# A change to a kernel

A Trainium2 kernel in raw Bass. Each change is traced through the code before it is run; then its result is given, and at the end why.

## The inputs

From the reference program:

~~~python
kernel_name = 'mk_prb_d2_jaxref_r8_c2f5c0'
~~~

The reference program's inputs, by name, type and shape:

~~~text
L0_attn_x: float32 [4, 512, 256]
L0_attn_wq: float32 [256, 256]
L0_attn_bq: float32 [256]
L0_attn_wk: float32 [256, 256]
L0_attn_bk: float32 [256]
L0_attn_wv: float32 [256, 256]
L0_attn_bv: float32 [256]
L0_attn_wo: float32 [256, 256]
L0_attn_bo: float32 [256]
L0_ffn_router_weight: float32 [32, 256]
L0_ffn_e_bias: float32 [32]
L0_ffn_Wg: float32 [32, 176, 256]
L0_ffn_Wu: float32 [32, 176, 256]
L0_ffn_Wd: float32 [32, 256, 176]
L0_ffn_sWg: float32 [352, 256]
L0_ffn_sWu: float32 [352, 256]
L0_ffn_sWd: float32 [256, 352]
L1_attn_Wq: float32 [16, 256]
L1_attn_Wk: float32 [16, 256]
L1_attn_Wog: float32 [256, 256]
L1_attn_Wig: float32 [256, 256]
L1_attn_g_weight: float32 [256]
L1_ffn_gate_weight: float32 [8, 256]
L1_ffn_gate_w: float32 [8, 176, 256]
L1_ffn_up_w: float32 [8, 176, 256]
L1_ffn_down_w: float32 [8, 256, 176]
L1_ffn_sh_gate_w: float32 [352, 256]
L1_ffn_sh_up_w: float32 [352, 256]
L1_ffn_sh_down_w: float32 [256, 352]
~~~

## The kernel

This version passes the check below. Parts that the changes do not touch are left out, as marked.

~~~python
from contextlib import ExitStack
import numpy as np
import concourse.bass as bass
from concourse import mybir
F32 = mybir.dt.float32
F32R = mybir.dt.float32r
I32 = mybir.dt.int32
U32 = mybir.dt.uint32
ALU = mybir.AluOpType
ACT = mybir.ActivationFunctionType
AX_X = mybir.AxisListType.X
P = 128
D = 256
KD = D // P
BATCH, SEQ = 4, 512
T = BATCH * SEQ
BLK = 512
NBLK = T // BLK
NT = T // P
HT = NT // 2
HEAD = 16
NH = P // HEAD
LN_EPS = 1e-5
TINY = 1e-8
# ... lines 25 to 28 left out
SHARED = 2 * F0
SC = 3
FH = F0 // 2
PAIRS = HT * P * TOPK0
NB = PAIRS // P + E0 - 1
SLOTS = NB * P
XB_RING, WD_RING, YB_RING, YK_RING = 4, 3, 3, 6
FILL_ROWS = 5
FILLS = SLOTS // (P * FILL_ROWS)
SCATTERS = HT * TOPK0
FILL_DEPTH, SCATTER_DEPTH = 2, 4
W_EARLY = 13
W_CHUNKS = ((0, W_EARLY), (W_EARLY, 19), (19, 26), (26, E0))
W_PIECES = (1, 6, 7, 6)
EXPERT_BYTES = KD * 2 * F0 * 4
NB1 = HT * TOPK1 + E1 - 1
SLOTS1 = NB1 * P
SCATTERS1 = HT * TOPK1
CH = 32
NCH = SEQ // CH
GLA_SCALE = float(HEAD) ** -0.5
QUARTERS = 4
C_ID, C_HEADS, C_CAUSAL, C_NEGL, C_START = 0, P, 2 * P, 3 * P, 4 * P
C_TRI = C_START + SEQ
C_EPS = C_TRI + G1 * G1
C_HSEL = C_EPS + 1
C_THR = C_HSEL + NH
C_PIDX = C_THR + HT
C_ALL = C_PIDX + 1
V_BQ, V_GW, V_ROUTE0 = 0, 2, 4
V_ROUTE1 = V_ROUTE0 + KD * E0
V_ALL = V_ROUTE1 + KD * E1
R_BKV, R_BO, R_EB = 0, 2 * D, 3 * D
R_ALL = R_EB + E0
KVW = P + 2
SW = P + NH
STD_AT, WIDTH_AT, LOGITS_AT, ROUTE_AT = 0, 2, 6, 7
PLACE_AT = ROUTE_AT + 6
TABLE_AT = PLACE_AT + 2
KQ_AT, DECAY_AT, CHUNKS_AT = 0, 2, 8
MEAN_AT = CHUNKS_AT + NCH
OUT_AT = MEAN_AT + NBLK + 1
LAST_STEP = OUT_AT + 4 * NBLK
class Block:
    def __init__(self, layer, half, b, routed):
        self.layer, self.half, self.b, self.routed = layer, half, b, routed
        self.tile, self.part = HT * half + b // 2, b % 2
        self.g = self.n = self.before = self.added = 0
BLOCKS = [Block(0, _h, _b, True) for _h in range(2) for _b in range(NB)]
BLOCKS += [Block(1, 0, _b, False) for _b in range(2 * HT)] + [Block(1, 0, _b, True) for _b in range(NB1)]
BLOCKS += [Block(1, 1, _b, False) for _b in range(HT)] + [Block(1, 1, _b, True) for _b in range(NB1)]
BLOCKS += [Block(1, 1, _b, False) for _b in range(HT, 2 * HT)]
ROUTED = []
_added = 0
for _g, _k in enumerate(BLOCKS):
    _k.g, _k.n, _k.before, _k.added = _g, len(ROUTED), len(ROUTED), _added
    if _k.routed:
        ROUTED.append(_k)
    elif _k.part == 1:
        _added += 1
ALL_BLOCKS = len(BLOCKS)
LAYER0_BLOCKS = 2 * NB
SHARED1 = 2 * HT
GATHERS = 2 * SCATTERS + 2 * SCATTERS1
PREP_AT = (NB + 9 + SCATTERS * 4 // 5, LAYER0_BLOCKS + 3 + (SCATTERS - 1) * 2 // 5 + 1)
COMBINE_AT = {}
for _n in range(SCATTERS):
    COMBINE_AT.setdefault(NB + 8 + _n * 4 // 5, []).append(_n)
    COMBINE_AT.setdefault(LAYER0_BLOCKS + 3 + _n * 2 // 5, []).append(SCATTERS + _n)
for _n in range(SCATTERS1):
    COMBINE_AT.setdefault(PREP_AT[1] + TABLE_AT + 8 + _n * 2 // 3, []).append(2 * SCATTERS + _n)
    COMBINE_AT.setdefault(ALL_BLOCKS - HT + 3 + _n * 2 // 5, []).append(2 * SCATTERS + SCATTERS1 + _n)
RECUR_AT = PREP_AT[1] + LOGITS_AT + 2
END_AT = max(RECUR_AT + LAST_STEP, max(COMBINE_AT) + 1)
SLOT_SUMS_AT = (2, 9)
EXPERT_ROW_AT = (12, 14)
def needed(n):
    return n > 0
def build(nc, x_nat, w_attn, sh_gu, sh_dn, wgu0, wdn0, wgu1, wdn1, sh_gu1, sh_dn1, vecs, rows, consts, w_gla, out):
    with ExitStack() as ctx:
        def sem(name):
            return ctx.enter_context(nc.semaphore(name))
        def f(ap):
            return ap.bitcast(F32)
        banks = ctx.enter_context(nc.psum_tensor("banks", [P, 8, BLK], F32))
        bank = [banks[:, i, :] for i in range(8)]
        def region(start, limit):
            cursor = [start]
            def at(name, shape, dt=F32):
                size = 4
                for n in shape[1:]:
                    size *= n
                t = nc.alloc_sbuf_tensor_at(name, shape, dt, offset=cursor[0])
                cursor[0] += -(-size // 32) * 32
                assert cursor[0] <= limit, (name, cursor[0], limit)
                return t
            return at
        BASE, END = 4224, 229368 // 32 * 32
        XN_AT = BASE
        ACC_AT = XN_AT + 16384
        TOK_AT = ACC_AT + 16384
        W_AT = TOK_AT + 16384
        HI_AT = W_AT + E0 * EXPERT_BYTES
        SP_AT = HI_AT + 2 * 16384
        WD_AT = SP_AT + 14080
        YK_AT = WD_AT + WD_RING * 2 * D * 4
        SMALL_AT = YK_AT + YK_RING * D * 4
# ... lines 136 to 244 left out
        xg = [nc.dram_tensor(f"xg{h}", (SLOTS, D), F32).ap() for h in range(2)]
        yg = [nc.dram_tensor(f"yg{h}", (SLOTS, D), F32).ap() for h in range(2)]
        xg1 = [nc.dram_tensor(f"xg1{h}", (SLOTS1, D), F32).ap() for h in range(2)]
        yg1 = [nc.dram_tensor(f"yg1{h}", (SLOTS1, D), F32).ap() for h in range(2)]
# ... lines 249 to 317 left out
        y_done = sem("y_done")
        combined = sem("combined")
        var1_done = sem("var1_done")
        std1_done = sem("std1_done")
# ... lines 322 to 357 left out
        y1_tp = sem("y1_tp")
        y_turned = sem("y_turned")
        chain = sem("chain")
        pool_chain = sem("pool_chain")
        state_clear = sem("state_clear")
        block = ctx.enter_context(nc.Block())
        def blk(c):
            return slice(c * BLK, (c + 1) * BLK)
        def of_ring(n, s, size):
            return len(range(s, n, size))
        def whole(ap):
            return ap.rearrange("p a n -> p (a n)")
        @block.sync
        def _(sp):
            def tokens_in(c):
                sp.dma_start(acc[:, 4 * c:4 * c + 4, :], x_nat[blk(c), :].rearrange("(j p) d -> p j d", p=P))\
                    .then_inc(x_in[c], 16)
            def fill(h):
                rows_ = xg[h].rearrange("(n p r) d -> n p (r d)", p=P, r=FILL_ROWS)
                for n in range(FILLS * h, FILLS * (h + 1)):
                    s = n % FILL_DEPTH
                    if n >= FILL_DEPTH:
                        sp.wait_ge(fill_in[s], 16 * (n // FILL_DEPTH))
                    sp.dma_start(rows_[n - FILLS * h], zeros[:]).then_inc(fill_in[s], 16)
            def experts_in(first, last, c):
                sp.dma_start(wgu[:, first:last], wgu0[:, first:last]).then_inc(w_in[c], 16)
# ... lines 384 to 397 left out
            for h in range(2):
                for first in range(0, NB1, FILL_ROWS):
                    r = min(FILL_ROWS, NB1 - first)
                    sp.dma_start(xg1[h][first * P:(first + r) * P, :].rearrange("(p r) d -> p (r d)", r=r),
                                 zeros[:, 0:r * D]).then_inc(fill1_in, 16)
            def block_rows(k):
                x, y = (xg, xg1)[k.layer], k.n % XB_RING
                if k.b == 0 and k.layer == 0:
                    for s in range(SCATTER_DEPTH):
                        sp.wait_ge(scat_in[s], 16 * of_ring(SCATTERS * (k.half + 1), s, SCATTER_DEPTH))
                elif k.b == 0:
                    sp.wait_ge(scat1_in[k.half], 16 * SCATTERS1)
                if k.n >= XB_RING:
                    sp.wait_ge(x_tp, k.n - XB_RING + 1)
                sp.dma_start(xb[:, y, :], x[k.half][k.b * P:(k.b + 1) * P, :]).then_inc(xb_in[y], 16)
# ... lines 413 to 425 left out
            def block_out(k):
                y = (yg, yg1)[k.layer][k.half]
                sp.wait_ge(y_done, k.n + 1)
                sp.dma_start(y[k.b * P:(k.b + 1) * P, :], yb[:, k.n % YB_RING, :]).then_inc(y_st[k.n % YB_RING], 16)
# ... lines 430 to 437 left out
            sp.wait_ge(wk_done, 2)
            for g in range(ALL_BLOCKS + 1):
                if g >= 1 and BLOCKS[g - 1].routed:
                    block_out(BLOCKS[g - 1])
                if g + 2 < ALL_BLOCKS and BLOCKS[g + 2].routed:
                    down_weights(BLOCKS[g + 2])
                if g + 4 < ALL_BLOCKS and BLOCKS[g + 4].routed:
                    block_rows(BLOCKS[g + 4])
                if W_EARLY + g < E0:
# ... lines 447 to 456 left out
            for c in range(NBLK):
                sp.wait_ge(y_turned, 2 * c + 2)
                sp.wait_ge(combined, GATHERS if c >= 2 else GATHERS - SCATTERS1)
                sp.dma_start(out[blk(c), :].rearrange("(j p) d -> p j d", p=P), acc[:, 4 * c:4 * c + 4, :])\
                    .then_inc(stored, 16)
            sp.wait_ge(stored, 16 * NBLK)
        @block.gpsimd
        def _(pool):
# ... lines 465 to 482 left out
            def rows_out(h):
                pool.wait_ge(slots_done, h + 1)
                for s in range(FILL_DEPTH):
                    pool.wait_ge(fill_in[s], 16 * of_ring(FILLS * (h + 1), s, FILL_DEPTH))
                for i in range(SCATTERS):
                    t, k = HT * h + i // TOPK0, i % TOPK0
                    n = TOPK0 * t + k
# ... lines 490 to 492 left out
                    if h == 1:
                        pool.wait_ge(gu_mm, 1 + i)
                    elif i < SCATTERS // 2:
                        pool.wait_ge(sh_dn_mm, 5 + i // 3)
                    else:
                        pool.wait_ge(kv_mm, 1 + (i - SCATTERS // 2) // 2)
                    pool.indirect_dma_start(xg[h], bass.IndirectOffsetOnAxis(ap=slot_idx[:, t, k:k + 1], axis=0),
                                            tok[:, t, :], None).then_inc(scat_in[s], 16)
            def outputs_in(layer, h):
                per, y = (TOPK0, TOPK1)[layer], (yg, yg1)[layer][h]
                idx = (slot_idx, slot_idx1)[layer]
                done = NB * (h + 1) if layer == 0 else LAYER0_BLOCKS + NB1 * (h + 1)
                for s in range(YB_RING):
                    pool.wait_ge(y_st[s], 16 * of_ring(done, s, YB_RING))
                for i in range(HT * per):
                    n = HT * per * h + i + 2 * SCATTERS * layer
                    t, k = HT * h + i // per, i % per
                    if n >= YK_RING:
                        pool.wait_ge(combined, n - YK_RING + 1)
                    pool.indirect_dma_start(yk[:, n % YK_RING, :], None, y,
                                            bass.IndirectOffsetOnAxis(ap=idx[:, t, k:k + 1], axis=0))\
                        .then_inc(yk_in[n % YK_RING], 16)
            def rows_out1(h):
                pool.wait_ge(slots1_done, h + 1)
                pool.wait_ge(fill1_in, 16 * 2 * -(-NB1 // FILL_ROWS))
                for t in range(HT * h, HT * h + HT):
                    for k in range(TOPK1):
                        if h == 0:
                            pool.wait_ge(gu_mm, PREP_AT[0] + PLACE_AT + 3 + TOPK1 * t + k)
                        pool.indirect_dma_start(xg1[h], bass.IndirectOffsetOnAxis(ap=slot_idx1[:, t, k:k + 1], axis=0),
                                                tok[:, t, :], None).then_inc(scat1_in[h], 16)
# ... lines 524 to 542 left out
        def _(pe):
            eye = cst[:, C_ID:C_ID + P]
            everything = slice(None)
            def to_width(c, k):
                pe.wait_ge(nat_normed, c + 1)
                if c >= 1:
                    pe.wait_ge(normed, 2 * c + k - 1)
                for j in range(4):
                    mm = pe.transpose(bank[6 + k][:, j * P:(j + 1) * P],
                                      tok[:, 4 * c + j, k * P:(k + 1) * P], eye)
                mm.then_inc(width_tp, 1)
            def logits0(h):
                pe.wait_ge(rows_in, 32)
                pe.wait_ge(normed, 4 * h + 4)
                for t in range(HT):
                    for k in range(KD):
                        mm = pe.matmul(bank[7][:, t * E0:(t + 1) * E0],
                                       xn[:, k, (HT * h + t) * P:(HT * h + t + 1) * P],
                                       vec[:, V_ROUTE0 + k * E0:V_ROUTE0 + (k + 1) * E0], start=k == 0, stop=k == 1)
                mm.then_inc(logits_done, 1)
            def slot_sums(h):
# ... lines 564 to 569 left out
                pe.matmul(rank_, ones[:], upto[:].rearrange("p e t -> p t e"),
                          start=True, stop=False, skip_group_check=True)
                pe.matmul(rank_, cst[:, C_NEGL:C_NEGL + P], mask[:, h].rearrange("p e t -> p t e"),
                          start=False, stop=True, skip_group_check=True)
                pe.matmul(bank[7][:, D:D + E0], ones[:], upto[:, :, HT - 1],
                          start=True, stop=True, skip_group_check=True).then_inc(slot_mm, 1)
            def expert_row(h):
                pe.wait_ge(expert_done, h + 1)
                pe.matmul(bank[7][0:1, 3 * P:3 * P + NB], e_col[:, h, :], cst[:, C_ID:C_ID + NB],
                          start=True, stop=True, skip_group_check=True).then_inc(table_mm, 1)
            def shared_gate(t):
                if t == 0:
                    pe.wait_ge(shared_in, 32)
                if t >= 2:
                    pe.wait_ge(sh_silu, t - 1)
                for k in range(KD):
                    mm = pe.matmul(bank[2 * (t % 2)][:, 0:SHARED], xn[:, k, t * P:(t + 1) * P],
                                   shw[:, k, 0:SHARED], start=k == 0, stop=k == 1)
                mm.then_inc(sh_gate_mm, 1)
            def shared_up(t):
                if t >= 2:
                    pe.wait_ge(sh_hid, t - 1)
                for k in range(KD):
                    mm = pe.matmul(bank[2 * (t % 2) + 1][:, 0:SHARED], xn[:, k, t * P:(t + 1) * P],
                                   shw[:, k, SHARED:2 * SHARED], start=k == 0, stop=k == 1)
                mm.then_inc(sh_up_mm, 1)
            def shared_turn(t):
                pe.wait_ge(sh_hid, t + 1)
                if t >= 1:
                    pe.wait_ge(sh_turned, t)
                for c, at in enumerate((0, P, SHARED - P)):
                    mm = pe.transpose(bank[4][:, c * P:(c + 1) * P], sh_h[:, t % 2, at:at + P], eye)
                mm.then_inc(sh_tp, 1)
            def shared_down(t):
                pe.wait_ge(sh_turned, t + 1)
                if t >= 2:
                    pe.wait_ge(sh_added, t - 1)
                for c in range(SC):
                    mm = pe.matmul(bank[5 + t % 2][:, 0:D], sh_t[:, t % 2, c, :], shd[:, c, :],
                                   start=c == 0, stop=c == SC - 1, skip_group_check=True)
                mm.then_inc(sh_dn_mm, 1)
            pe.wait_ge(const_in, 16)
# ... lines 612 to 647 left out
            def query_product(b, m):
                if b >= 1:
                    pe.wait_ge(q_biased, 2 * (b - 1) + m + 1)
                for k in range(KD):
                    mm = pe.matmul(bank[2 + m][:], w0[:, k, m * P:(m + 1) * P], xn[:, k, blk(b)],
                                   start=k == 0, stop=k == 1)
                mm.then_inc(q_mm, 1)
            def state_product(b, hb):
                pe.wait_ge(kv_full, b + 1)
                if b >= 1:
                    pe.wait_ge(state_masked, 2 * b)
                for j in range(4):
                    mm = pe.matmul(bank[4][:, hb * KVW:hb * KVW + P + 1], kv[:, b % 2, j, hb, 0:P],
                                   kv[:, b % 2, j, 2 + hb, 0:P + 1], start=j == 0, stop=j == 3,
                                   skip_group_check=True)
                mm.then_inc(state_mm, 1)
            def ratio_product(t):
                b, j = divmod(t, 4)
                pe.wait_ge(state_masked, 2 * b + 2)
                pe.wait_ge(q_full, b + 1)
                if t >= 1:
                    pe.wait_ge(attn_nat, t)
                else:
                    pe.wait_ge(sh_added, NT)
                for hb in range(2):
                    mm = pe.matmul(bank[5][:, hb * SW:(hb + 1) * SW], qf[:, b % 2, hb, j * P:(j + 1) * P],
                                   state[:, hb, :], start=True, stop=True, skip_group_check=True)
                mm.then_inc(ratio_mm, 1)
            def attn_turn(b, k):
                pe.wait_ge(attn_nat, 4 * b + 4)
                if b >= 1:
                    pe.wait_ge(attn_turned, 2 * (b - 1) + k + 1)
                elif k == 0:
                    pe.wait_ge(table_done, 2)
                for j in range(4):
                    mm = pe.transpose(bank[6 + k][:, j * P:(j + 1) * P], a_nat[:, j, k * P:(k + 1) * P], eye)
                mm.then_inc(attn_tp, 1)
            def out_product(t):
                b, j = divmod(t, 4)
                pe.wait_ge(attn_turned, 2 * b + 2)
                if j < 2:
                    pe.wait_ge(kv_biased, min(4 * b + 8, NT))
                if t >= 2:
                    pe.wait_ge(attn_added, t - 1)
                for k in range(KD):
                    mm = pe.matmul(bank[j % 2][:, 0:D], at_[:, k, j * P:(j + 1) * P], w0[:, k, 3 * D:4 * D],
                                   start=k == 0, stop=k == 1)
                mm.then_inc(projected, 1)
            def block_turn(k):
                pe.wait_ge(xb_in[k.n % XB_RING], 16 * (k.n // XB_RING + 1))
                if k.n >= 1:
                    pe.wait_ge(xt_done, k.n)
                for c in range(KD):
                    mm = pe.transpose(bank[4][:, c * P:(c + 1) * P], xb[:, k.n % XB_RING, c * P:(c + 1) * P], eye)
                mm.then_inc(x_tp, 1)
            expert = [None, None]
            def block_expert(k):
                if k.layer == 0:
                    expert[k.g % 2] = pe.value_load(table[0:1, k.half, k.b:k.b + 1], min_val=0, max_val=E0 - 1)
                elif k.routed:
                    if k.b == 0:
                        pe.wait_ge(table1_done, k.half + 1)
                    expert[k.g % 2] = pe.value_load(table1[0:1, k.half, k.b:k.b + 1], min_val=0, max_val=E1 - 1)
# ... lines 711 to 738 left out
            def block_hidden_turn(k):
                pe.wait_ge(hid_done, k.g + 1)
                if k.g >= 1:
                    pe.wait_ge(ht_done, k.g)
                for c in range(2):
                    mm = pe.transpose(bank[6][0:FH, c * P:(c + 1) * P], hb_[:, k.g % 2, c * FH:(c + 1) * FH], eye)
                mm.then_inc(ht_tp, 1)
# ... lines 746 to 781 left out
            def prepare(h, n, end):
# ... lines 783 to 806 left out
                elif n == PLACE_AT:
                    pe.wait_ge(upto1_done, h + 1)
                    pe.matmul(side[:, 0:HT * E1], ones[:], upto1[:].rearrange("p e t -> p t e"),
                              start=True, stop=False, skip_group_check=True)
                    pe.matmul(side[:, 0:HT * E1], cst[:, C_NEGL:C_NEGL + P], mask1[:].rearrange("p e t -> p t e"),
                              start=False, stop=True, skip_group_check=True)
                    pe.matmul(side[:, P:P + E1], ones[:], upto1[:, :, HT - 1], start=True, stop=True,
                              skip_group_check=True).then_inc(slot1_mm, 1)
                elif n == TABLE_AT:
                    pe.wait_ge(expert1_done, h + 1)
                    pe.matmul(side[0:1, 2 * P:2 * P + NB1], e_col1[:, h, :], cst[:, C_ID:C_ID + NB1],
                              start=True, stop=True, skip_group_check=True).then_inc(table1_mm, 1)
            def recurrence_product(w):
                pe.wait_ge(normed1, 2 * QUARTERS)
                pe.wait_ge(kq_made, BATCH)
                for b in range(BATCH):
                    for k in range(KD):
                        mm = pe.matmul(bank[w][:], kq[:, k, w, b, :], xn[:, k, blk(b)],
                                       start=b == 0 and k == 0, stop=b == 3 and k == 1, skip_group_check=True)
                mm.then_inc(gla_kq_mm, 1)
            def chunk_front(i):
# ... lines 828 to 837 left out
                pe.matmul(bank[1][:, 0:P], k_bd[:, i].rearrange("p b s -> p (b s)"),
                          q_bd[:, i].rearrange("p b s -> p (b s)"), start=True, stop=True).then_inc(sc_mm, 1)
            def chunk_back(i):
                pe.wait_ge(v_done, i + 1)
                pe.matmul(bank[0][:, 0:D], ke[:, i % 2, :], v_nat[:, i % 2, :], start=True, stop=True,
                          skip_group_check=True).then_inc(upd_mm, 1)
                pe.wait_ge(sc_done, i + 1)
                for m in range(KD):
                    o = bank[1][:, m * P:(m + 1) * P]
                    pe.matmul(o, v_nat[:, i % 2, m * P:(m + 1) * P], sc[:, i % 2, :], start=True, stop=False,
                              skip_group_check=True)
                    mm = pe.matmul(o, s_st[:, i % 2, m * P:(m + 1) * P],
                                   q_bd[:, i].rearrange("p b s -> p (b s)"), start=False, stop=True,
                                   skip_group_check=True)
                mm.then_inc(o_mm, 1)
            def mean_square(c):
                pe.wait_ge(osq_done, c + 1)
                if c == 0:
                    pe.wait_ge(s_done, NCH)
                for t in range(4 * c, 4 * c + 4):
                    j = t % 4
                    for k in range(KD):
                        mm = pe.matmul(bank[0][:, t:t + P], square[:, c % 2, k, j * P:(j + 1) * P],
                                       mean_w[:], start=k == 0, stop=k == 1)
                mm.then_inc(ms_mm, 1)
            def gate_product(c, m):
# ... lines 864 to 868 left out
                for k in range(KD):
                    pe.matmul(bank[m][:], w1_raw[:, k, 2 * HEAD + D + m * P:2 * HEAD + D + (m + 1) * P],
                              xn[:, k, blk(c)], start=k == 0, stop=False, skip_group_check=True)
                for k in range(KD):
                    mm = pe.matmul(bank[m][:], w1_raw[:, k, 2 * HEAD + m * P:2 * HEAD + (m + 1) * P],
                                   o_t[:, k, blk(c)], start=False, stop=k == 1, skip_group_check=True)
                mm.then_inc(go_mm, 1)
            def output_turn(c, a):
                pe.wait_ge(y1_done, 2 * c + 2)
                if c or a:
                    pe.wait_ge(y_turned, 2 * c + a)
                else:
                    pe.wait_ge(table1_done, 2)
                for j in range(2):
                    for k in range(KD):
                        mm = pe.transpose(side[:, j * D + k * P:j * D + (k + 1) * P],
                                          square[:, c % 2, k, (2 * a + j) * P:(2 * a + j + 1) * P], eye)
                mm.then_inc(y1_tp, 1)
# ... lines 887 to 902 left out
            def steps(g, end):
                for h in range(2):
                    prepare(h, g - PREP_AT[h], end)
                recur(g - RECUR_AT, end)
            block_turn(BLOCKS[0])
            block_turn(BLOCKS[1])
# ... lines 909 to 912 left out
            for g in range(END_AT):
                nxt = BLOCKS[g + 1] if g + 1 < ALL_BLOCKS else None
                if nxt:
                    block_up(nxt, 0)
                if g < ALL_BLOCKS:
                    block_hidden_turn(BLOCKS[g])
                if nxt:
                    block_up(nxt, 1)
                if g + 2 < ALL_BLOCKS:
                    block_expert(BLOCKS[g + 2])
                if g + 2 < ALL_BLOCKS and BLOCKS[g + 2].routed:
                    block_turn(BLOCKS[g + 2])
                steps(g, 0)
                if g < ALL_BLOCKS:
                    block_down(BLOCKS[g])
                steps(g, 1)
        @block.scalar
        def _(act):
            v = nc.scalar
            eps = cst[:, C_EPS:C_EPS + 1]
            def norm_std(c):
                act.wait_ge(var_done, c + 1)
                v.activation(rstd[:, 4 * c:4 * c + 4], mean_var[:, 4 * c:4 * c + 4, 1], ACT.Sqrt, bias=eps)\
                    .then_inc(std_done, 1)
            def width_out(c):
                for k in range(KD):
                    act.wait_ge(width_tp, 2 * c + k + 1)
                    v.copy(xn[:, k, blk(c)], bank[6 + k]).then_inc(normed, 1)
            def scores(h):
                act.wait_ge(logits_done, h + 1)
                v.activation(score[:, HT * h:HT * h + HT].rearrange("p t e -> p (t e)"), bank[7][:, 0:HT * E0],
                             ACT.Sigmoid).then_inc(score_done, 1)
            def shared_silu(t):
                act.wait_ge(sh_gate_mm, t + 1)
                if t >= 2:
                    act.wait_ge(sh_hid, t - 1)
                v.activation(sh_s[:, t % 2, :], bank[2 * (t % 2)][:, 0:SHARED], ACT.Silu).then_inc(sh_silu, 1)
            def shared_turned(t):
                act.wait_ge(sh_tp, t + 1)
                if t >= 2:
                    act.wait_ge(sh_dn_mm, t - 1)
                v.copy(sh_t[:, t % 2].rearrange("p c n -> p (c n)"), bank[4][:, 0:SC * P]).then_inc(sh_turned, 1)
# ... lines 955 to 971 left out
            def kv_exp(b):
                act.wait_ge(kv_min, 4 * b + 4)
                e = kvx[:].rearrange("p j n -> p (j n)")
                v.activation(e, e, ACT.Exp).then_inc(kv_exped, 1)
            def query_bias(b, m):
                u = 2 * b + m
                act.wait_ge(q_mm, u + 1)
                if b >= 2:
                    act.wait_ge(ratio_mm, 4 * (b - 1))
                v.activation(qf[:, b % 2, m, :], bank[2 + m], ACT.Identity, bias=vec[:, V_BQ + m:V_BQ + m + 1])\
                    .then_inc(q_biased, 1)
            def query_exp(b):
                act.wait_ge(q_min, 2 * b + 2)
                e = qx[:].rearrange("p m n -> p (m n)")
                v.activation(e, e, ACT.Exp).then_inc(q_exped, 1)
            def attn_out(b, k):
                act.wait_ge(attn_tp, 2 * b + k + 1)
                if b >= 1:
                    act.wait_ge(projected, 4 * b)
                v.copy(at_[:, k, :], bank[6 + k]).then_inc(attn_turned, 1)
# ... lines 992 to 1000 left out
            def block_turned(k):
                act.wait_ge(x_tp, k.n + 1)
                if k.n >= 2:
                    act.wait_ge(gu_mm, ROUTED[k.n - 2].g + 1)
                v.copy(xt[:, k.n % 2].rearrange("p k n -> p (k n)"), bank[4][:, 0:D]).then_inc(xt_done, 1)
            def block_silu(k):
                act.wait_ge(gu_mm, k.g + 1)
                if k.g >= 2:
                    act.wait_ge(hid_done, k.g - 1)
                v.activation(sg[:, k.g % 2, :], bank[2 + k.g % 2][:, 0:F0], ACT.Silu).then_inc(sg_done, 1)
            def block_result(k):
                act.wait_ge(d_mm, k.g + 1)
                if k.n >= YB_RING:
                    act.wait_ge(y_st[k.n % YB_RING], 16 * (k.n // YB_RING))
                v.copy(yb[:, k.n % YB_RING, :], bank[7][:, 0:D]).then_inc(y_done, 1)
            def prepare(h, n, end):
# ... lines 1017 to 1019 left out
                if n == STD_AT:
                    act.wait_ge(var1_done, h + 1)
                    v.activation(rstd[:, tiles], mean_var[:, tiles, 1], ACT.Sqrt, bias=eps).then_inc(std1_done, 1)
                elif WIDTH_AT <= n < LOGITS_AT:
                    q = n - WIDTH_AT
                    act.wait_ge(width1_tp, QUARTERS * h + q + 1)
                    v.copy(xn[:, :, (8 * h + 2 * q) * P:(8 * h + 2 * q + 2) * P],
                           bank[5].rearrange("p (k n) -> p k n", k=KD)).then_inc(normed1, 1)
                elif n == ROUTE_AT:
                    act.wait_ge(score1_done, 1 + h)
                    v.activation(pick1[:, tiles], score1[:, tiles], ACT.Exp).then_inc(softmax_exp, 1)
            def chunk_act(i):
                act.wait_ge(v_tp, i + 1)
                if i >= 2:
                    act.wait_ge(o_mm, i - 1)
                v.copy(v_nat[:, i % 2, :], bank[0][:, 0:D])
                v.copy(ke[:, i % 2, :], bank[0][:, D:D + P]).then_inc(v_done, 1)
            def o_out(i):
                act.wait_ge(o_mm, i + 1)
                for m in range(KD):
                    cp = v.copy(o_t[:, m, :].rearrange("p (b c s) -> p c b s", b=BATCH, s=CH)[:, i],
                                bank[1][:, m * P:(m + 1) * P].rearrange("p (b s) -> p b s", b=BATCH))
                cp.then_inc(o_done, 1)
            def o_square(c):
                act.wait_ge(o_done, NCH)
                if c >= 2:
                    act.wait_ge(ms_mm, c - 1)
                v.activation(square[:, c % 2], o_t[:, :, blk(c)], ACT.Square).then_inc(osq_done, 1)
# ... lines 1048 to 1072 left out
            def steps(g, end):
                for h in range(2):
                    prepare(h, g - PREP_AT[h], end)
                recur(g - RECUR_AT, end)
            block_turned(BLOCKS[0])
            block_turned(BLOCKS[1])
            block_silu(BLOCKS[0])
            for g in range(END_AT):
                if g + 1 < ALL_BLOCKS:
                    block_silu(BLOCKS[g + 1])
                if g + 2 < ALL_BLOCKS and BLOCKS[g + 2].routed:
                    block_turned(BLOCKS[g + 2])
                steps(g, 0)
                if g < ALL_BLOCKS and BLOCKS[g].routed:
                    block_result(BLOCKS[g])
                steps(g, 1)
        @block.vector
        def _(dve):
            v = nc.vector
            links = [0]
            def link(ins):
                links[0] += 1
                ins.then_inc(chain, 1)
                dve.wait_ge(chain, links[0])
            def stats(tiles):
                for t in tiles:
                    last = v.bn_stats(bn[:, t, :], acc[:, t, :])
                link(last)
                for t in tiles:
                    last = v.bn_aggr(mean_var[:, t, :], bn[:, t, :])
                return last
            def normalise(t, out):
                return v.tensor_scalar(out, acc[:, t, :], mean_var[:, t, 0:1], rstd[:, t:t + 1],
                                       ALU.subtract, ALU.mult)
            def norm_stats(c):
                dve.wait_ge(x_in[c], 16)
                stats(range(4 * c, 4 * c + 4)).then_inc(var_done, 1)
            def norm_apply(c):
                dve.wait_ge(std_done, c + 1)
                link(v.reciprocal(rstd[:, 4 * c:4 * c + 4], rstd[:, 4 * c:4 * c + 4]))
                for t in range(4 * c, 4 * c + 4):
                    last = normalise(t, tok[:, t, :])
                last.then_inc(nat_normed, 1)
# ... lines 1116 to 1163 left out
            def choose(h):
                tiles = slice(HT * h, HT * h + HT)
                if h == 1:
                    dve.wait_ge(slot_mm, 1)
                else:
                    dve.wait_ge(const_made, 1)
                link(v.tensor_tensor(mask[:, h].rearrange("p e t -> p t e"), rep[:, tiles], pick[:, tiles],
                                     ALU.not_equal))
                v.tensor_tensor_scan(upto[:].rearrange("p e t -> p (e t)"), reset[:].rearrange("p e t -> p (e t)"),
                                     mask[:, h].rearrange("p e t -> p (e t)"), 0.0, ALU.mult, ALU.add)\
                    .then_inc(upto_done, 1)
# ... lines 1175 to 1192 left out
            def block_experts(h):
                link(v.tensor_scalar(is_end[:, h], ends[:, h], cst[:, C_PIDX:C_PIDX + 1], None, ALU.is_le))
                link(v.tensor_reduce(e_col[:, h], is_end[:, h], AX_X, ALU.add))
                v.tensor_scalar(e_col[:, h], e_col[:, h], float(E0 - 1), None, ALU.min).then_inc(expert_done, 1)
            def expert_table(h):
                dve.wait_ge(table_mm, h + 1)
                v.tensor_copy(table[0:1, h, 0:NB], bank[7][0:1, 3 * P:3 * P + NB]).then_inc(table_done, 1)
            def slot_weights(h):
                tiles = slice(HT * h, HT * h + HT)
                shape = [P, HT, TOPK0, E0]
                link(v.tensor_tensor(wk_eq[:], slot[:, h].unsqueeze(2).to_broadcast(shape),
                                     top_slot[:, tiles].unsqueeze(3).to_broadcast(shape), ALU.is_equal))
                link(v.tensor_tensor(wk_eq[:], wk_eq[:], rep[:, tiles].unsqueeze(2).to_broadcast(shape), ALU.mult))
                ins = v.tensor_reduce(wk[:, tiles], wk_eq[:], AX_X, ALU.add)
                ins.then_inc(wk_done, 1)
            ROUTING = {
# ... lines 1209 to 1225 left out
            def shared_hidden(t):
                dve.wait_ge(sh_silu, t + 1)
                dve.wait_ge(sh_up_mm, t + 1)
                if t >= 2:
                    dve.wait_ge(sh_tp, t - 1)
                v.tensor_tensor(sh_h[:, t % 2, :], sh_s[:, t % 2, :], bank[2 * (t % 2) + 1][:, 0:SHARED], ALU.mult)\
                    .then_inc(sh_hid, 1)
            def shared_add(t):
                dve.wait_ge(sh_dn_mm, t + 1)
                dve.wait_ge(bo_added, t // 4 + 1)
                v.tensor_tensor(acc[:, t, :], bank[5 + t % 2][:, 0:D], acc[:, t, :], ALU.add)\
                    .then_inc(sh_added, 1)
# ... lines 1238 to 1254 left out
            def kv_bias(t):
                b, j = divmod(t, 4)
                dve.wait_ge(kv_mm, t + 1)
                if b >= 2:
                    dve.wait_ge(state_mm, 2 * (b - 1))
                v.tensor_tensor(kv[:, b % 2, j, :, 0:P], bank[j % 2].rearrange("p (g n) -> p g n", n=P),
                                row[:, R_BKV:R_BKV + 2 * D].rearrange("p (g n) -> p g n", n=P), ALU.add)\
                    .then_inc(kv_biased, 1)
                dve.wait_ge(kv_biased, t + 1)
                v.tensor_scalar(kvx[:, j, :].rearrange("p (g n) -> p g n", n=P), kv[:, b % 2, j, 0:2, 0:P],
                                0.0, None, ALU.min).then_inc(kv_min, 1)
            def query_min(b, m):
                u = 2 * b + m
                dve.wait_ge(q_biased, u + 1)
                v.tensor_scalar(qx[:, m, :], qf[:, b % 2, m, :], 0.0, None, ALU.min).then_inc(q_min, 1)
            def elu_plus_one(values, exps):
                return v.scalar_tensor_tensor(out=values, in0=values, scalar=0.0, in1=exps,
                                              op0=ALU.max, op1=ALU.add)
            def keys_full(b):
                dve.wait_ge(kv_exped, b + 1)
                for g in range(2):
                    last = elu_plus_one(kv[:, b % 2, :, g, 0:P], kvx[:, :, g * P:(g + 1) * P])
                last.then_inc(kv_full, 1)
            def queries_full(b):
                dve.wait_ge(q_exped, b + 1)
                elu_plus_one(qf[:, b % 2], qx[:]).then_inc(q_full, 1)
            def mask_state(b, hb):
                dve.wait_ge(state_mm, 2 * b + 2)
                if b >= 1:
                    dve.wait_ge(ratio_mm, 4 * b)
                own_ = bank[4][:, hb * KVW:hb * KVW + P + 1]
                v.tensor_tensor(state[:, hb, 0:P], own_[:, 0:P], cst[:, C_HEADS:C_HEADS + P], ALU.mult)
                v.tensor_scalar(state[:, hb, P:SW], cst[:, C_HSEL:C_HSEL + NH], own_[:, P:P + 1], None,
                                ALU.mult).then_inc(state_masked, 1)
            def ratio(t):
                both = bank[5][:, 0:2 * SW].rearrange("p (a n) -> p a n", a=2)
                dve.wait_ge(ratio_mm, t + 1)
                link(v.tensor_scalar(inv[:], both[:, :, P:SW], TINY, None, ALU.add))
                link(v.reciprocal(inv[:], inv[:]))
                if t >= 4:
                    dve.wait_ge(attn_tp, t // 4 * 2)
                v.tensor_tensor(a_nat[:, t % 4].rearrange("p (a h e) -> p a h e", a=2, h=NH),
                                both[:, :, 0:P].rearrange("p a (h e) -> p a h e", h=NH),
                                inv[:].unsqueeze(3).to_broadcast([P, 2, NH, HEAD]), ALU.mult).then_inc(attn_nat, 1)
            def attn_add(t):
                dve.wait_ge(projected, t + 1)
                v.tensor_tensor(acc[:, t, :], bank[t % 2][:, 0:D], acc[:, t, :], ALU.add).then_inc(attn_added, 1)
# ... lines 1302 to 1309 left out
                        ratio(4 * (b - 1) + j)
                if b < BATCH:
                    query_min(b, 0)
                    query_min(b, 1)
                    keys_full(b)
                    queries_full(b)
                    mask_state(b, 0)
                    mask_state(b, 1)
                if b >= 1:
                    for j in range(4):
                        attn_add(4 * (b - 1) + j)
                if b < 2:
                    slot_weights(b)
            def block_hidden_turned(k):
                dve.wait_ge(ht_tp, k.g + 1)
                if k.g >= 2:
                    dve.wait_ge(d_mm, k.g - 1)
                v.tensor_copy(ht[:, k.g % 2].rearrange("p c n -> p (c n)"), bank[6][0:FH, 0:D]).then_inc(ht_done, 1)
            def block_hidden(k):
                dve.wait_ge(sg_done, k.g + 1)
                if k.g >= 2:
                    dve.wait_ge(ht_tp, k.g - 1)
                v.tensor_tensor(hb_[:, k.g % 2, :], sg[:, k.g % 2, :], bank[2 + k.g % 2][:, F0:2 * F0], ALU.mult)\
                    .then_inc(hid_done, 1)
            def block_shared(k):
                dve.wait_ge(d_mm, k.g + 1)
                v.tensor_tensor(acc[:, k.tile, :], bank[7][:, 0:D], acc[:, k.tile, :], ALU.add).then_inc(sh1_added, 1)
            def combine(n):
                layer = int(n >= 2 * SCATTERS)
                t, k = divmod(n - 2 * SCATTERS * layer, (TOPK0, TOPK1)[layer])
                dve.wait_ge(yk_in[n % YK_RING], 16 * (n // YK_RING + 1))
                if n:
                    dve.wait_ge(combined, n)
                v.scalar_tensor_tensor(out=acc[:, t, :], in0=yk[:, n % YK_RING, :],
                                       scalar=(wk, wk1)[layer][:, t, k:k + 1], in1=acc[:, t, :],
                                       op0=ALU.mult, op1=ALU.add).then_inc(combined, 1)
                if layer == 0 and k == TOPK0 - 1:
                    dve.wait_ge(combined, n + 1)
                    last = stats((t,))
                    if t % HT == HT - 1:
                        last.then_inc(var1_done, 1)
            def wide(n):
                return tuple(wide1[:, a, 0:HT * n * n].rearrange("p (t a b) -> p t a b", t=HT, a=n) for a in range(2))
            def group_order(gr):
                a, b = wide(G1)
                mine = gr.unsqueeze(3).to_broadcast([P, HT, G1, G1])
                other = gr.unsqueeze(2).to_broadcast([P, HT, G1, G1])
                tri = cst[:, C_TRI:C_TRI + G1 * G1].rearrange("p (a b) -> p a b", b=G1).unsqueeze(1)\
                    .to_broadcast([P, HT, G1, G1])
                v.tensor_tensor(a, other, mine, ALU.is_gt)
                link(v.tensor_tensor(b, other, mine, ALU.is_equal))
                link(v.tensor_tensor(b, b, tri, ALU.mult))
                link(v.tensor_tensor(a, a, b, ALU.add))
            def route1(h, n):
                tiles = slice(HT * h, HT * h + HT)
                w8, ex, total, masked = score1[:, tiles], pick1[:, tiles], tot1[:, tiles], rep1[:, tiles]
                two = ex.rearrange("p t (g e) -> p t g e", g=G1)
                gr, best, rest = group1[:, tiles], top1[:, tiles], rank1[:, tiles]
                if n == LOGITS_AT:
                    dve.wait_ge(logits1_done, h + 1)
                    link(v.tensor_copy(w8, bank[5][:, 0:HT * E1].rearrange("p (t e) -> p t e", e=E1)))
                    link(v.tensor_reduce(total[:, :, 0], w8, AX_X, ALU.max))
                    v.tensor_tensor(w8, w8, total.to_broadcast([P, HT, E1]), ALU.subtract).then_inc(score1_done, 1)
                elif n == ROUTE_AT:
                    dve.wait_ge(softmax_exp, h + 1)
                    link(v.tensor_reduce(total[:, :, 0], ex, AX_X, ALU.add))
                    link(v.reciprocal(total, total))
                    link(v.tensor_tensor(ex, ex, total.to_broadcast([P, HT, E1]), ALU.mult))
                    link(v.tensor_tensor(gr, two[:, :, :, 0], two[:, :, :, 1], ALU.max))
                elif n == ROUTE_AT + 1:
                    group_order(gr)
                elif n == ROUTE_AT + 2:
                    link(v.tensor_reduce(rest[:, :, 0:G1], wide(G1)[0], AX_X, ALU.add))
                    link(v.tensor_scalar(gr, rest[:, :, 0:G1], float(TOPG1), None, ALU.is_lt))
                    link(v.tensor_tensor(masked.rearrange("p t (g e) -> p t g e", g=G1), two,
                                         gr.unsqueeze(3).to_broadcast([P, HT, G1, E1 // G1]), ALU.mult))
                elif n == ROUTE_AT + 3:
                    for t in range(HT):
                        last = v.max(best[:, t, :], masked[:, t, :])
                    link(last)
                    link(v.memset(best[:, :, TOPK1:8], 3e38))
                elif n == ROUTE_AT + 4:
                    for t in range(HT):
                        last = v.match_replace(rest[:, t, :], best[:, t, :], masked[:, t, :], -3e38)
                    link(last)
                elif n == ROUTE_AT + 5:
                    chosen = mask1[:].rearrange("p e t -> p t e")
                    if h:
                        dve.wait_ge(slot1_mm, h)
                    link(v.tensor_tensor(chosen, rest, masked, ALU.not_equal))
                    v.tensor_tensor_scan(upto1[:].rearrange("p e t -> p (e t)"),
                                         reset1[:].rearrange("p e t -> p (e t)"),
                                         mask1[:].rearrange("p e t -> p (e t)"), 0.0, ALU.mult, ALU.add)\
                        .then_inc(upto1_done, 1)
                elif n == PLACE_AT:
                    chosen = mask1[:].rearrange("p e t -> p t e")
                    dve.wait_ge(slot1_mm, h + 1)
                    link(v.tensor_tensor(over1[:], bank[5][:, P:P + E1].unsqueeze(2).to_broadcast([P, E1, HT]),
                                         cst[:, C_THR:C_THR + HT].unsqueeze(1).to_broadcast([P, E1, HT]), ALU.is_gt))
                    link(v.tensor_reduce(n_blocks1[:], over1[:], AX_X, ALU.add))
                    link(v.tensor_tensor_scan(ends1[:], ones[:, 0:E1], n_blocks1[:], 0.0, ALU.mult, ALU.add))
                    link(v.tensor_tensor(bases1[:], ends1[:], n_blocks1[:], ALU.subtract))
                    link(v.tensor_scalar(bases1[:], bases1[:], float(P), 1.0, ALU.mult, ALU.add))
                    link(v.tensor_tensor(slot1[:], bank[5][:, 0:HT * E1].rearrange("p (t e) -> p t e", e=E1),
                                         bases1[:].unsqueeze(1).to_broadcast([P, HT, E1]), ALU.add))
                    link(v.tensor_tensor(slot1[:], slot1[:], chosen, ALU.mult))
                    for t in range(HT):
                        m = v.max(top_slot1[:, HT * h + t, :], slot1[:, t, :])
                    link(m)
                    v.tensor_scalar(slot_idx1[:, tiles], top_slot1[:, tiles, 0:TOPK1], -1.0, None, ALU.add)\
                        .then_inc(slots1_done, 1)
                elif n == PLACE_AT + 1:
                    link(v.tensor_scalar(is_end1[:], ends1[:], cst[:, C_PIDX:C_PIDX + 1], None, ALU.is_le))
                    link(v.tensor_reduce(e_col1[:, h], is_end1[:], AX_X, ALU.add))
                    v.tensor_scalar(e_col1[:, h], e_col1[:, h], float(E1 - 1), None, ALU.min)\
                        .then_inc(expert1_done, 1)
                elif n == TABLE_AT:
                    dve.wait_ge(table1_mm, h + 1)
                    v.tensor_copy(table1[0:1, h, 0:NB1], bank[5][0:1, 2 * P:2 * P + NB1]).then_inc(table1_done, 1)
                    shape = [P, HT, TOPK1, E1]
                    link(v.tensor_tensor(wk1_eq[:], slot1[:].unsqueeze(2).to_broadcast(shape),
# ... lines 1431 to 1478 left out
            def chunk_values(i):
                if i >= 2:
                    dve.wait_ge(v_tp, i - 1)
                v.tensor_copy(x_chunk[:, i % 2], xn[:].rearrange("p k (b c s) -> p c k b s", b=BATCH, s=CH)[:, i])\
                    .then_inc(chunk_in, 1)
            def chunk_scores(i):
                dve.wait_ge(sc_mm, i + 1)
                if i >= 2:
                    dve.wait_ge(o_mm, i - 1)
                v.tensor_tensor(sc[:, i % 2, :], bank[1][:, 0:P], cst[:, C_CAUSAL:C_CAUSAL + P],
                                ALU.mult).then_inc(sc_done, 1)
            def chunk_state(i):
                dve.wait_ge(upd_mm, i + 1)
                dve.wait_ge(o_mm, i + 1)
                if i:
                    dve.wait_ge(s_done, i)
                v.scalar_tensor_tensor(out=s_st[:, (i + 1) % 2, :], in0=s_st[:, i % 2, :],
                                       scalar=run[:, (i + 1) * CH - 1:(i + 1) * CH], in1=bank[0][:, 0:D],
                                       op0=ALU.mult, op1=ALU.add).then_inc(s_done, 1)
            def output(c, m):
                dve.wait_ge(go_silu, 2 * c + m + 1)
                if c == 0:
                    dve.wait_ge(ms_mm, NBLK)
                elif c >= 2:
                    dve.wait_ge(y1_tp, 2 * (c - 1))
                v.scalar_tensor_tensor(out=square[:, c % 2, m, :], in0=o_t[:, m, blk(c)],
                                       scalar=vec[:, V_GW + m:V_GW + m + 1], in1=og_gate[:, m, :],
                                       op0=ALU.mult, op1=ALU.mult).then_inc(y1_done, 1)
            def output_add(c, a):
                dve.wait_ge(y1_tp, 2 * c + a + 1)
                for j in range(2):
                    t = 4 * c + 2 * a + j
                    last = v.scalar_tensor_tensor(out=acc[:, t, :], in0=bank[5][:, j * D:(j + 1) * D],
                                                  scalar=rms[:, t:t + 1], in1=acc[:, t, :],
                                                  op0=ALU.mult, op1=ALU.add)
                last.then_inc(y_turned, 1)
            def recur(n, end):
                if end == 0:
                    if CHUNKS_AT <= n < MEAN_AT:
                        chunk_scores(n - CHUNKS_AT)
                    return
                if DECAY_AT <= n < DECAY_AT + 6:
                    decays(n - DECAY_AT)
                if CHUNKS_AT <= n < MEAN_AT:
                    chunk_state(n - CHUNKS_AT)
                if CHUNKS_AT - 1 <= n < MEAN_AT - 1:
                    chunk_values(n - CHUNKS_AT + 1)
                if n == MEAN_AT + NBLK:
                    dve.wait_ge(rms_std, 1)
                    link(v.reciprocal(rms[:], rms[:]))
                if OUT_AT <= n < LAST_STEP:
                    c, part = divmod(n - OUT_AT, 4)
                    if part < 2:
                        output(c, part)
                    else:
                        output_add(c, part - 2)
            def steps(g, end):
                for h in range(2):
                    prepare(h, g - PREP_AT[h], end)
                recur(g - RECUR_AT, end)
            block_hidden(BLOCKS[0])
            for g in range(END_AT):
                if g < ALL_BLOCKS:
                    block_hidden_turned(BLOCKS[g])
                if g + 1 < ALL_BLOCKS:
                    block_hidden(BLOCKS[g + 1])
                steps(g, 0)
                for n in COMBINE_AT.get(g, ()):
                    combine(n)
                if g < ALL_BLOCKS and not BLOCKS[g].routed and BLOCKS[g].part == 1:
                    block_shared(BLOCKS[g])
                steps(g, 1)
# ... lines 1551 to 1566 left out
def _by_partition(a):
    return np.ascontiguousarray(a.reshape(KD, P, -1).transpose(1, 0, 2))
def _gate_up(gates, ups):
    w = np.concatenate([gates, ups], axis=1).transpose(0, 2, 1)
    return np.ascontiguousarray(w.reshape(-1, KD, P, 2 * F0).transpose(2, 0, 1, 3))
def _down(w):
    w = w.transpose(0, 2, 1)
    return np.ascontiguousarray(w.reshape(-1, 2, FH, D).transpose(0, 2, 1, 3))
def _shared_down(w):
    out = np.zeros((P, SC, D), np.float32)
    out[:, 0], out[:, 1] = w[0:P], w[P:2 * P]
    over = 3 * P - SHARED
    out[over:, 2] = w[2 * P:]
    return out
def kernel(**inputs):
# ... lines 1582 to 1607 left out
    }
    nc = bacc.Bacc("TRN2", target_bir_lowering=False, num_devices=1,
                   dynamic_dma_scratch_size=4096)
    arrays, args = {}, {}
    for name, v in data.items():
        arrays[f"in_{name}"] = v
        args[name] = nc.dram_tensor(f"in_{name}", v.shape, mybir.dt.from_np(v.dtype), kind="ExternalInput").ap()
    args["out"] = nc.dram_tensor("out", (T, D), F32, kind="ExternalOutput").ap()
# ... lines 1616 to 1619 left out
~~~

## The check

Each version is built for the chip and then run in the instruction-level simulator with its race detector on. The run must end, and the outputs must be finite and agree with the reference within bounds. A version can fail by a data race, a semaphore race, a deadlock, NaN or inf, wrong values, a read of memory that it has not written, or a refusal by the build. The simulator fills memory that was never written with NaN and refuses most reads of bytes that still belong to an earlier tile.

## Change 1, to the kernel above

~~~diff
--- before.py
+++ after.py
@@ -63,7 +63,7 @@
 KVW = P + 2
 SW = P + NH
 STD_AT, WIDTH_AT, LOGITS_AT, ROUTE_AT = 0, 2, 6, 7
-PLACE_AT = ROUTE_AT + 6
+PLACE_AT = ROUTE_AT + 4
 TABLE_AT = PLACE_AT + 2
 KQ_AT, DECAY_AT, CHUNKS_AT = 0, 2, 8
 MEAN_AT = CHUNKS_AT + NCH
@@ -76,8 +76,10 @@
         self.g = self.n = self.before = self.added = 0
 BLOCKS = [Block(0, _h, _b, True) for _h in range(2) for _b in range(NB)]
 BLOCKS += [Block(1, 0, _b, False) for _b in range(2 * HT)] + [Block(1, 0, _b, True) for _b in range(NB1)]
-BLOCKS += [Block(1, 1, _b, False) for _b in range(HT)] + [Block(1, 1, _b, True) for _b in range(NB1)]
-BLOCKS += [Block(1, 1, _b, False) for _b in range(HT, 2 * HT)]
+SHARED_LAST = 4
+BLOCKS += [Block(1, 1, _b, False) for _b in range(2 * HT - SHARED_LAST)]
+BLOCKS += [Block(1, 1, _b, True) for _b in range(NB1)]
+BLOCKS += [Block(1, 1, _b, False) for _b in range(2 * HT - SHARED_LAST, 2 * HT)]
 ROUTED = []
 _added = 0
 for _g, _k in enumerate(BLOCKS):
@@ -97,7 +99,7 @@
     COMBINE_AT.setdefault(LAYER0_BLOCKS + 3 + _n * 2 // 5, []).append(SCATTERS + _n)
 for _n in range(SCATTERS1):
     COMBINE_AT.setdefault(PREP_AT[1] + TABLE_AT + 8 + _n * 2 // 3, []).append(2 * SCATTERS + _n)
-    COMBINE_AT.setdefault(ALL_BLOCKS - HT + 3 + _n * 2 // 5, []).append(2 * SCATTERS + SCATTERS1 + _n)
+    COMBINE_AT.setdefault(ALL_BLOCKS - SHARED_LAST + 3 + _n * 2 // 5, []).append(2 * SCATTERS + SCATTERS1 + _n)
 RECUR_AT = PREP_AT[1] + LOGITS_AT + 2
 END_AT = max(RECUR_AT + LAST_STEP, max(COMBINE_AT) + 1)
 SLOT_SUMS_AT = (2, 9)
@@ -1378,21 +1380,19 @@
                     link(v.tensor_tensor(gr, two[:, :, :, 0], two[:, :, :, 1], ALU.max))
                 elif n == ROUTE_AT + 1:
                     group_order(gr)
-                elif n == ROUTE_AT + 2:
                     link(v.tensor_reduce(rest[:, :, 0:G1], wide(G1)[0], AX_X, ALU.add))
                     link(v.tensor_scalar(gr, rest[:, :, 0:G1], float(TOPG1), None, ALU.is_lt))
                     link(v.tensor_tensor(masked.rearrange("p t (g e) -> p t g e", g=G1), two,
                                          gr.unsqueeze(3).to_broadcast([P, HT, G1, E1 // G1]), ALU.mult))
-                elif n == ROUTE_AT + 3:
+                elif n == ROUTE_AT + 2:
                     for t in range(HT):
                         last = v.max(best[:, t, :], masked[:, t, :])
                     link(last)
                     link(v.memset(best[:, :, TOPK1:8], 3e38))
-                elif n == ROUTE_AT + 4:
                     for t in range(HT):
                         last = v.match_replace(rest[:, t, :], best[:, t, :], masked[:, t, :], -3e38)
                     link(last)
-                elif n == ROUTE_AT + 5:
+                elif n == ROUTE_AT + 3:
                     chosen = mask1[:].rearrange("p e t -> p t e")
                     if h:
                         dve.wait_ge(slot1_mm, h)
~~~

### Trace

1. Hunks in order.
- `PLACE_AT` goes from `ROUTE_AT + 6` (13) to `ROUTE_AT + 4` (11), so `TABLE_AT` goes from 15 to 13. Touched: bank 5/`side`, `slot1_mm`, `slots1_done`, `table1_mm`, `table1_done`, and the `gu_mm` count in `rows_out1`.
- Layer-1 half-1 `BLOCKS`: 8 shared, NB1 routed, 8 shared become 12 shared, NB1 routed, 4 shared. Touched: `g`, `n`, `before`, `added`, rings, bank 7.
- The last combines start from `ALL_BLOCKS - SHARED_LAST + 3`.
- `route1` packs six routing steps into four: `wide1`, `rest`, `gr`, `masked`, `best`.

2. Constants. TOPK0, E0, TOPK1 and E1 are left out. `W_PIECES` ends in 6 after 26, so E0 looks like 32. The pacing waits `sh_dn_mm` and `kv_mm` up to 16 fit TOPK0 = 8. Then NB = 95, LAYER0_BLOCKS = 190, and PREP_AT = (95+9+51, 190+3+25+1) = (155, 219). For layer 1 an example is TOPK1 = 2, E1 = 16, NB1 = 31. These are inferred; relations matter more than values.

3. Do the merged steps lose a dependence? `group_order` ends with `link(v.tensor_tensor(a, a, b, ALU.add))`, and `link` waits on `chain`, so the reduce of `wide(G1)[0]` follows a completed write. The reduce, `is_lt` and `mult` are each linked. In step 9, `link(last)` follows the `v.max` loop, the memset of `best[:, :, TOPK1:8]` is linked, and `match_replace` is followed by `link(last)`. Step 10 reads `rest` after that. The Trainium skill's VectorE page says that AWS's compiler treats a same-engine read after write as needing a semaphore; every such edge still has one.

4. Step numbers: 7, 8, 9, 10, then `PLACE_AT` 11, 12, `TABLE_AT` 13. No branch collides and no gap appears. The dispatch in `prepare` is partly left out.

5. Bank 5 at PLACE. PE runs `pe.wait_ge(upto1_done, h + 1)` before writing `side`. `upto1_done` comes at step 10, after the linked copy of the logits at step 6. DVE reads at step 11 behind `slot1_mm, h + 1`. For h = 1, rewriting `mask1` waits `slot1_mm, h`. The first trip is g = 166 and the second g = 230, so the two halves do not mix. The table product waits `expert1_done`, and `output_turn` waits `table1_done, 2`. Closed for the printed users.

6. Could earlier PLACE break `rows_out1(0)`? It waits `slots1_done, 1`, set at g = 166, then `gu_mm` from 155+11+3 = 169. For the last t = 7, k = 1 that is 184. These are reachable, and layer-1 routed rows are first wanted near g = 202. The data edge is `slots1_done`, so the changed count is only pacing.

7. Does the earlier half-0 combine deadlock? Half-0 routed blocks occupy g = 206 to 236. The first combine is at 219+13+8 = 240, formerly 242. Its gather needs the `y_st` of block 236. Before that combine DVE has issued `block_hidden_turned` through 240, so PE can finish `block_down(236)`, ACT can finish `block_result`, and SP stores at its g = 237. The old placement, where the combine at 242 needed these outputs, bounds NB1; parameter sets of the form 8·TOPK1+E1-1 with E1 of 8 or 16 that fit it give at most 31, so 240 still clears.

8. Half-1 routed start: 206+31+12 = 249, formerly 245. SP's `block_rows` waits `scat1_in[1]` at its g = 245. Those scatters need `slots1_done, 2` from g = 230. If pool first does the half-0 gathers, the last (n = 15) needs ten layer-1 combines, reached at 246. DVE reaches 246 on shared blocks 237 to 248, which need no routed rows. Slack grew.

9. Last combines. The last routed block is ALL_BLOCKS-5 and the first combine ALL_BLOCKS-1. The old pair was ALL_BLOCKS-9 and ALL_BLOCKS-5, the same distance of four. DVE has passed the needed `ht_done`, so there is no cycle. `END_AT` uses `max(COMBINE_AT) + 1`, so every combine is issued. The half-0 combines end at 250, well before 283, keeping n ascending for `dve.wait_ge(combined, n)`.

10. Pairing and the accumulator. A split of 12 and 4 keeps both parts of a tile adjacent, as `part == 1` and bank 7 require. `added` and `before` are recomputed by the loop over `BLOCKS`. Is `acc` ordered between the shared add and the combine? Tile 15 is added at ALL_BLOCKS-1. Its first combine, n = 14, is at ALL_BLOCKS+4 behind `combined` increments issued after that add on DVE, whose queue is strict FIFO. Tile 14 has more distance. `output_add` for tiles 14 and 15 falls at 271, between other DVE work and behind `y1_tp`. The stores of `c >= 2` wait `GATHERS`, reached after the last shared add.

11. Rings: `xb`, `yb` and `yk` indices use n, whose routed order is unchanged. Shared blocks 8 to 11 change parity of `g`, but the banks and buffers alternate by `k.g % 2` of consecutive blocks. `block_up`, `block_down`, `down_weights` and `decays`, and any aliasing with them, are left out.

12. Weighing: no printed fault. The riskiest access is the first combine pulled to g = 240, closed by the half-0 routed blocks ending at 236 and by `yk_in`; next is the last shared add beside the combines, closed by `dve.wait_ge(combined, n)`. The forecast is a pass, with residual risk in the hidden lines.

Verdict before the run: it passes the check (chance of passing: 86 in 100).

### Result

The version failed with a data race.

~~~text
RaceCondition: Single-core race (core 0)
READ(acc_50) without proper synchronization with prior op WRITE(acc_50) which is DVE instruction #1304, but this READ is only synchronized with DVE instructions through #1303.
Prior Instruction I-22506 : DVE TensorScalarPtr wait:S[y1_tp]>=5 out=[dt.float32@acc_50_set+2048:[[4096, 128], [1, 256]]] in=[dt.float32@banks_set+2560:[[4096, 128], [1, 256]], dt.float32@rms_87_set+8:[[16, 128], [1, 1]], dt.float32@acc_50_set+2048:[[4096, 128], [1, 256]]] op0=AluOpType.mult reverse0=False op1=AluOpType.add reverse1=False apply_transpose=False is_tensor_scalar_addr=False is_scalar_tensor_tensor=True is_tensor_tensor_scan=False negate_second_output=False 
Current Instruction I-22513 : DVE TensorScalarPtr wait:S[combined]>=144 out=[dt.float32@acc_50_set+2048:[[4096, 128], [1, 256]]] in=[dt.float32@yk_95_set:[[1536, 128], [1, 256]], dt.float32@wk1_86_set+16:[[32, 128], [1, 1]], dt.float32@acc_50_set+2048:[[4096, 128], [1, 256]]] op0=AluOpType.mult reverse0=False op1=AluOpType.add reverse1=False apply_transpose=False is_tensor_scalar_addr=False is_scalar_tensor_tensor=True is_tensor_tensor_scan=False negate_second_output=False  update:S[combined]++1
~~~

## Trying a fix

The message's first op waits `y1_tp` >= 5 and uses `rms` +8: it is `output_add(2, 0)`, j = 0, writing `acc` tile 8. The reader waits `combined` >= 144 with `wk1` +16: it is `combine(144)`, also tile 8. That wait covers only combines issued much earlier. The `SHARED_LAST` line of `COMBINE_AT` sets it off. With TOPK1 = 2 and a likely NB1 = 23, ALL_BLOCKS is 268, so the combine moves from g = 263 to 267, just behind the add at 266. Recounting also puts `combine(153)` before `output_add(3, 0)` at 270, `combine(154)` after that add, and `combine(156)` and `combine(157)` around `output_add(3, 1)` at 271. A repair must order both directions. Waiting at each producer does so whatever the schedule.

~~~diff
--- before.py
+++ after.py
@@ -1346,4 +1346,6 @@
                                        scalar=(wk, wk1)[layer][:, t, k:k + 1], in1=acc[:, t, :],
                                        op0=ALU.mult, op1=ALU.add).then_inc(combined, 1)
+                if layer == 1:
+                    dve.wait_ge(combined, n + 1)
                 if layer == 0 and k == TOPK0 - 1:
                     dve.wait_ge(combined, n + 1)
@@ -1513,4 +1515,5 @@
                                                   op0=ALU.mult, op1=ALU.add)
                 last.then_inc(y_turned, 1)
+                dve.wait_ge(y_turned, 2 * c + a + 1)
             def recur(n, end):
                 if end == 0:
~~~

`output_add` calls run in ascending order, so call (c, a) brings `y_turned` to exactly 2c + a + 1. Each layer-1 combine likewise brings `combined` to n + 1. Both waits follow their own increments on DVE, so they cannot deadlock, and no other engine's count changes. Every later accumulator access is then ordered in both directions. What remains is a hidden fault in left-out lines, such as bank 7 or the weight rings near the end, which the race may have masked. Chance of passing: 90 in 100.

The patched version passed the check.

The run confirms that the two waits together clear the check. It proves neither alone, and the patched version was not run on a chip. The patch cures the race and keeps the whole change, but it waits after each `output_add` and layer-1 combine even where the next write is to another tile. Waiting on `y_turned` before `combine` would also order the reported pair. "Every later accumulator access" rests on more than the two new waits: `block_shared` gets none of its own, and its writes are ordered by waits around it. The step numbers in the try rest on constants whose lines are left out; the racing pair itself is read from the message.

## Why change 1 failed

The Trainium skill's VectorE page says that AWS's compiler treats a same-engine read after write as needing a semaphore. Before the change, the tile 8 and 9 combines preceded `output(2, 1)`, whose `y1_done`, through `output_turn` and `y1_tp`, protected `output_add(2, 0)`. That page measured that one intervening DVE op removed the stale read; here the second `output_add` write and `block_hidden_turned` intervene, so harm on a chip is not settled.

The trace in hindsight. Step 10 failed. It dismissed `output_add` as "between other DVE work and behind `y1_tp`", but computed only tiles 14 and 15 and never compared tiles 8 to 13 with the combines. `y1_tp` orders the read of bank 5, not a later combine's read of `acc`. Its argument for the shared add holds, because the `combined` increments it names come from combines issued after that add. It does not carry over here, and strict FIFO alone is no wait for a completed write.

Step 2's example E1 = 16 also misled. It gives NB1 = 31 and a first last-half combine at 190 + 27 + 62 = 279 before the change and 283 after it, both behind the last `output_add` at 271, so it shows no flip. Nor does it clash with the passing kernel. By then `block_hidden_turned` has waited on `ht_tp`, which PE raises after the `hid_done` of a `block_hidden` issued after those adds. The message speaks against the example: its reader is synchronized only through the instruction just before the first tile 8 write. NB1 = 23 fits that, since at step 267 the `ht_tp` wait reaches back only to `block_hidden` of step 266, which is issued before `output_add(2, 0)`.

Step 9 checked the spacing to routed blocks, but not to the recurrence, which stayed put. Step 12's "no printed fault" is false, since both sides of this pair are printed, and its closing reason, `dve.wait_ge(combined, n)`, covers the shared add but not this pair. The patched version supplies the missing waits at both producers.

To carry over. When a change shifts one accumulation schedule against another on the same tiles, compute both step numbers for every tile before and after. If the order flips, find the semaphore that orders the new direction, even on one engine.
